# A change to a kernel

A Trainium2 kernel in raw Bass. Each change is traced through the code before it is run; then its result is given, and at the end why.

## The inputs

The reference program's inputs, by name, type and shape:

~~~text
L0_attn_x: float32 [4, 1024, 128]
L0_attn_W1: float32 [128, 256]
L0_attn_b1: float32 [256]
L0_attn_W2: float32 [128, 256]
L0_attn_b2: float32 [256]
L0_attn_conv_w: float32 [256, 4]
L0_attn_conv_b: float32 [256]
L0_attn_A_log: float32 [256, 16]
L0_attn_x_proj_w: float32 [256, 96]
L0_attn_dt_proj_w: float32 [64, 256]
L0_attn_dt_proj_b: float32 [256]
L0_attn_D_skip: float32 [256]
L0_attn_Wo: float32 [256, 128]
L0_attn_bo: float32 [128]
L0_ffn_router_w: float32 [8, 128]
L0_ffn_gate_w: float32 [8, 352, 128]
L0_ffn_up_w: float32 [8, 352, 128]
L0_ffn_down_w: float32 [8, 128, 352]
L0_c: float32 [4, 128]
L0_wmod: float32 [128, 768]
~~~

## The kernel

This version passes the check below. Parts that the changes do not touch are left out, as marked.

~~~python
from contextlib import ExitStack
import concourse.bass as bass
from concourse import mybir
fp32 = mybir.dt.float32
int32 = mybir.dt.int32
ALU = mybir.AluOpType
ACT = mybir.ActivationFunctionType
AX = mybir.AxisListType
ds = bass.ds
P = 128
BATCH, SEQ, HID = 4, 1024, 128
MLP, NSTATE, DTRANK, CONVK = 256, 16, 64, 4
EXPERTS, INTER, TOPK = 8, 352, 2
NTOK = BATCH * SEQ
HALVES = MLP // P
BANK = 512
CH = SEQ // P
SEG = SEQ // BANK
SEGS = NTOK // BANK
CS = BANK // P
STEPS = SEGS * NSTATE
# ... lines 22 to 24 left out
RING, S_SLOTS, DBU_BANKS, DA_SLOTS, C_GROUP, LAG = 6, 3, 3, 6, 4, 3
INNER = [(c * P, min(P, INTER - c * P)) for c in range(-(-INTER // P))]
NIN = len(INNER)
XS_SLOTS = 4
SHARED = BATCH - 1
def tiles_for(rows):
    return rows * TOPK * SEQ // P + EXPERTS - 1
SHARED_TILES, LAST_TILES = -(-tiles_for(SHARED) // XS_SLOTS) * XS_SLOTS, tiles_for(1)
TILES = SHARED_TILES + LAST_TILES
# ... lines 34 to 39 stand in the diff
        eng.wait_ge(signal, count)
def pool_chunks(k):
    s = k // NSTATE
    return 1 + k % 2 if s < 2 else k % 2 if s == SEGS - 1 else 1
def act_scaled(k):
    return sum(CS - pool_chunks(j) for j in range(k + 1))
def pool_scaled(k):
    return sum(pool_chunks(j) > 0 for j in range(k + 1))
# ... lines 48 to 53 stand in the diff
            return ctx.enter_context(nc.sbuf_tensor(name, shape, dt))
        def sem(name):
            return ctx.enter_context(nc.semaphore(name))
        xT = sb("xT", [P, NTOK])
        ident = sb("ident", [P, P])
# ... lines 59 to 65 stand in the diff
        w2 = sb("w2", [P, MLP])
        wo = sb("wo", [P, HALVES, HID])
        xproj = sb("xproj", [P, HALVES, PROJ])
        dtw = sb("dtw", [DTRANK, MLP])
# ... lines 70 to 82 left out
        mod = sb("mod", [P, 6, BATCH])
        modt = sb("modt", [P, 2, BATCH])
        gabo = sb("gabo", [P, BATCH])
        gahalf = sb("gahalf", [P, BATCH])
# ... lines 87 to 97 stand in the diff
        sq = [sb(f"sq{k}", [P, BANK]) for k in range(2)]
        hT = [sb(f"hT{k}", [P, HALO + BANK]) for k in range(2)]
        small = sb("small", [P, 2, 3, CS])
        u = sb("u", [P, 2, HALVES, BANK])
# ... lines 102 to 110 left out
        dA = sb("dA", [P, DA_SLOTS, BANK])
        Cb = sb("Cb", [P, 2, C_GROUP, BANK])
        ring = sb("ring", [P, RING, HALVES, BANK])
# ... lines 114 to 120 stand in the diff
        stat = sb("stat", [P, 3, CS])
        prob = sb("prob", [P, SW])
        ahead = sb("ahead", [P, SW * EXPERTS])
        chosen = sb("chosen", [P, TOPK, RW])
        both = sb("both", [P, RW + RW + EXPERTS])
        ntile = sb("ntile", [P, EXPERTS])
        firsts = sb("firsts", [P, EXPERTS])
        starts = sb("starts", [P, EXPERTS])
        ends = sb("ends", [P, EXPERTS])
# ... lines 130 to 141 stand in the diff
        expert = sb("expert", [P, TILES], int32)
        ring_all = ring[:, :, :, :].rearrange("p r a t -> p (r a t)")
        wmod = ring_all[:, 0:6 * P].rearrange("p (k m) -> p k m", k=6)
        w1 = ring_all[:, 2 * BANK:2 * BANK + MLP]
# ... lines 146 to 148 left out
        GATH_SLOTS = 16
        gath = ring_all[:, 0:GATH_SLOTS * TOPK * HID].rearrange("p (q j h) -> p q j h", j=TOPK, h=HID)
        mix = ring_all[:, GATH_SLOTS * TOPK * HID:GATH_SLOTS * TOPK * HID + CH * HID].rearrange("p (c h) -> p c h", h=HID)
# ... lines 152 to 158 stand in the diff
        both_w = tiles_of(s_all, 4 * NIN * P, 2, INTER + NIN * P)
        psum = ctx.enter_context(nc.psum_tensor("psum", [P, 8 * BANK], fp32))
        def bank(i, n=1):
            return psum[:, i * BANK:(i + n) * BANK]
        PY = bank(0, 2)
        PYc = PY.rearrange("p (c m) -> p c m", c=CS)
        FB, FA, FT = bank(5), bank(6), bank(7)
# ... lines 166 to 168 left out
        PX, PM = bank(6)[:, 0:P], bank(7)
# ... lines 170 to 175 left out
        PIECES = ["fmean", "fvar", "frstd", "u0", "u1", "gate0", "gate1", "uT0", "uT1",
                  "xproj", "bt", "dt0", "dt1", "dT0", "dT1",
                  "yT0", "yT1", "wo", "tmean", "tvar", "trstd", "logit", "rows", "prefix"]
        filled = {n: sem(f"{n}_filled") for n in PIECES}
        read = {n: sem(f"{n}_read") for n in PIECES}
        loaded = {n: sem(f"load_{n}") for n in ("c", "attn", "gateup", "down")}
        loaded_x = [sem(f"loaded_x{b}") for b in range(BATCH)]
        zeroed = sem("zeroed")
        setup = sem("setup")
        siluc_ready, mod_filled, mod_step, a_exp, corr_ready, corr_filled, const_ready = (
            sem(n) for n in ("siluc_ready", "mod_filled", "mod_step", "a_exp", "corr_ready", "corr_filled", "const_ready"))
        sq_ready, lnv_ready, y0_ready, newton, halo_ready, h_ready = (
            [sem(f"{n}{k}") for k in range(2)] for n in ("sq_ready", "lnv_ready", "y0_ready", "newton", "halo_ready", "h_ready"))
        tanh_u, u_ready, gabo_added = sem("tanh_u"), sem("u_ready"), sem("gabo_added")
        av_ready, e_ready, lw_ready, w_ready, softplus_step, delta_ready = (
            sem(n) for n in ("av_ready", "e_ready", "lw_ready", "w_ready", "softplus_step", "delta_ready"))
        c_stored, c_loaded = sem("c_stored"), [sem(f"c_loaded{k}") for k in range(2)]
# ... lines 193 to 218 stand in the diff
        block = ctx.enter_context(nc.Block())
        def cut(f):
            return slice(f * BANK, (f + 1) * BANK)
        def writes(b):
            return 16 * b * TOPK * CS
# ... lines 224 to 228 left out
        SHARED_SEGS = SHARED * SEG
# ... lines 230 to 232 left out
        def tile_schedule(eng, tile, beside, combine):
            for t in range(MIX_STEP + BATCH * CH + 4):
# ... lines 235 to 237 left out
                if t < TILES + 2:
                    rnd = min(t // XS_SLOTS, (TILES - 1) // XS_SLOTS)
# ... lines 240 to 243 left out
        def _(sp):
            sp.dma_start(cT[:, :], cT_d).then_inc(loaded["c"], 16)
            sp.dma_start(wmod, wmod_d.rearrange("h (k m) -> h k m", k=6)).then_inc(loaded["c"], 16)
            sp.dma_start(bo[:, :], bo_d).then_inc(loaded["c"], 16)
            sp.dma_start(xT[:, 0:SEQ], xT_d[:, 0:SEQ]).then_inc(loaded_x[0], 16)
            sp.dma_start(w1, w1_d).then_inc(loaded["attn"], 16)
            sp.dma_start(convb, conv_d.rearrange("d k -> (d k)").partition_broadcast(P)).then_inc(loaded["attn"], 16)
            sp.dma_start(conv[:, :, :], conv_d.rearrange("(a p) m -> p a m", p=P)).then_inc(loaded["attn"], 16)
            sp.dma_start(cols[:, :, :], cols_d.rearrange("p (k a) -> p k a", k=5)).then_inc(loaded["attn"], 16)
            sp.dma_start(A[:, :, :], alog_d.rearrange("(a p) m -> p a m", p=P)).then_inc(loaded["attn"], 16)
            sp.dma_start(w2[:, :], w2_d).then_inc(loaded["attn"], 16)
            sp.dma_start(xproj[:, :, :], xproj_d.rearrange("(a p) m -> p a m", p=P)).then_inc(loaded["attn"], 16)
            sp.dma_start(dtw[:, :], dtw_d).then_inc(loaded["attn"], 16)
            sp.dma_start(wo[:, :, :], wo_d.rearrange("(a p) m -> p a m", p=P)).then_inc(loaded["attn"], 16)
            sp.dma_start(router[:, :], router_d).then_inc(loaded["attn"], 16)
            for b in range(1, BATCH):
                sp.dma_start(xT[:, b * SEQ:(b + 1) * SEQ], xT_d[:, b * SEQ:(b + 1) * SEQ]).then_inc(loaded_x[b], 16)
            def store_rows(f):
                sp.wait_ge(read["xproj"], f + 1)
                sp.dma_start(c_rows[f * NSTATE:(f + 1) * NSTATE, :], xp[DTRANK + NSTATE:PROJ, :]).then_inc(c_stored, 16)
            def load_rows(group_):
                first = group_ * C_GROUP
                sp.wait_ge(c_stored, 16 * (first // NSTATE + 1))
                wait(sp, prod_ready, first - C_GROUP)
                sp.dma_start(Cb[:, group_ % 2, :, :].rearrange("p n t -> p (n t)"),
                             c_rows[first:first + C_GROUP, :].rearrange("n t -> (n t)").partition_broadcast(P)
                             ).then_inc(c_loaded[group_ % 2], 16)
            store_rows(0)
# ... lines 272 to 284 stand in the diff
                clear(i)
            for s in range(SEGS):
                if s + 1 < SEGS:
# ... lines 288 to 295 left out
                if s == SEGS - 1:
                    sp.wait_ge(delta_ready, SEGS * HALVES)
# ... lines 298 to 306 left out
                            clear(early + (group_ - 2) * 3 + i)
            sp.wait_ge(read["dT1"], SEGS)
            sp.wait_ge(table_cleared, 16 * CLEARS)
# ... lines 310 to 351 stand in the diff
            nc.gpsimd.memset(ones[:, :], 1.0).then_inc(setup, 1)
# ... lines 353 to 360 stand in the diff
                                    pattern=[[1, P]], channel_multiplier=-1).then_inc(setup, 1)
            nc.gpsimd.affine_select(out=before[:, :, :], in_=before[:, :, :], compare_op=ALU.is_gt, fill=0.0, base=0,
                                    pattern=[[1, EXPERTS], [-1, EXPERTS]], channel_multiplier=0).then_inc(setup, 1)
            nc.gpsimd.affine_select(out=late[:, :], in_=late[:, :], compare_op=ALU.is_gt, fill=0.0, base=HALO,
# ... lines 365 to 376 stand in the diff
                if front is not None and gap == 17:
                    pool.wait_ge(read["fmean"], front + 1)
                    nc.gpsimd.tensor_scalar(xT[:, cut(front)], xT[:, cut(front)], gabo[:, front // SEG:front // SEG + 1], None,
                                            ALU.add).then_inc(gabo_added, 1)
# ... lines 381 to 386 stand in the diff
                s, n = divmod(k, NSTATE)
                own = pool_chunks(k)
                if own:
                    if n == 0:
                        pool.wait_ge(read["bt"], s + 1)
                        pool.wait_ge(read["dT1"], s + 1)
                    wait(pool, turned_in, HALVES * (k - S_SLOTS + 1))
# ... lines 394 to 396 left out
            pool.wait_ge(mod_step, MOD_STEPS)
# ... lines 398 to 402 left out
            for k in range(STEPS):
# ... lines 404 to 407 left out
                if s % SEG == 0:
                    nc.gpsimd.tensor_copy(state[:, n, :], ring[:, k % RING, :, BANK - 1]).then_inc(kept, 1)
                    pool.wait_ge(kept, s // SEG * NSTATE + n + 1)
                group_, own = divmod(k, C_GROUP)
                pool.wait_ge(c_loaded[group_ % 2], 16 * (group_ // 2 + 1))
                nc.gpsimd.tensor_tensor(ring[:, k % RING], ring[:, k % RING],
                                        Cb[:, group_ % 2, own, :].unsqueeze(1).to_broadcast([P, HALVES, BANK]),
# ... lines 415 to 443 stand in the diff
                return nc.tensor.matmul(out, lhsT, rhs, start=start, stop=stop)
            def turn(out, block_in, start=True):
                return nc.tensor.matmul(out, block_in, ident[0:block_in.shape[0], 0:block_in.shape[0]],
                                        is_transpose=True, start=start, stop=True, skip_group_check=True)
# ... lines 448 to 561 left out
            def prefix(call):
# ... lines 563 to 565 left out
                def work(out):
                    product(out[:, 0:width], below[:, :], both[:, RW:RW + width], True, False)
                    for j in range(1, chunks + 1):
                        at = RW - j * EXPERTS
# ... lines 570 to 572 left out
            def gap_work(gap, window):
                front_, inner_, tail_ = places(gap, window)
                call = routed(window)
# ... lines 576 to 646 left out
            def gate_up(k, par):
# ... lines 648 to 653 left out
                wait(pe, inner_ready, k - 1)
                if k == 1:
                    pe.wait_ge(y_out, SEGS)
# ... lines 657 to 659 left out
            def down(k, par, e):
# ... lines 661 to 663 left out
                wait(pe, o_read, k - 1)
# ... lines 665 to 667 left out
                last.then_inc(o_filled, 1)
            def combine(m):
                h, rest = divmod(m, CH // SEG)
                if rest == 0 and 1 <= h <= BATCH * SEG:
                    h -= 1
                    wait(pe, mt_read, h)
                    pe.wait_ge(mixed, (h + 1) * (CH // SEG * TOPK))
# ... lines 675 to 677 left out
            def tile(k, par, rnd):
                if k == SHARED_TILES:
                    pe.wait_ge(table, 3)
                if k + 1 < TILES:
                    slot = (par + 1) % XS_SLOTS
# ... lines 683 to 695 stand in the diff
            def square(name, f, k):
                act.wait_ge(read[name], f + 1)
                nc.scalar.activation(sq[k][:, :], xc[k][:, :], ACT.Square).then_inc(sq_ready[k], 1)
# ... lines 699 to 704 left out
            def modulate(name, f, k):
                b = f // SEG
                act.wait_ge(read[name], f + 1)
                nc.scalar.activation(hT[k][:, HALO:HALO + BANK], xc[k][:, :], ACT.Identity, scale=mod[:, 3 * k + 1, b:b + 1],
                                     bias=mod[:, 3 * k, b:b + 1]).then_inc(h_ready[k], 1)
            def front(gap, f):
# ... lines 711 to 716 left out
                if gap == 25:
                    wait(act, filled["gate1"], f)
                    old = zeros[:, 0:HALO] if f % SEG == 0 else hT[0][:, BANK:HALO + BANK]
                    nc.scalar.copy(hT[0][:, 0:HALO], old).then_inc(halo_ready[0], 1)
                    act.wait_ge(halo_ready[0], f + 1)
                    modulate("frstd", f, 0)
                if gap in (30, 3):
                    a = int(gap == 3)
                    act.wait_ge(filled[f"u{a}"], f + 1)
                    nc.scalar.activation(u[:, f % 2, a, :], FA, ACT.Tanh, scale=0.5, bias=zhalf[:, a:a + 1]
                                         ).then_inc(read[f"u{a}"], 1)
# ... lines 728 to 737 left out
            def project(gap, f):
# ... lines 739 to 746 left out
                if gap in (13, 15):
                    a = (gap - 13) // 2
                    act.wait_ge(filled[f"dt{a}"], f + 1)
                    wait(act, delta_ready, f * HALVES)
                    nc.scalar.activation(ev[:, a, :], FB, ACT.Abs, bias=cols[:, 3, a:a + 1]).then_inc(av_ready, 1)
                    nc.scalar.activation(rv[:, a, :], FB, ACT.Relu, bias=cols[:, 3, a:a + 1]).then_inc(read[f"dt{a}"], 1)
# ... lines 753 to 759 left out
                if gap in (18, 21):
                    a = (gap - 18) // 3
                    act.wait_ge(read["dt1"], f + 1)
                    wait(act, delta_ready, f * HALVES + a)
                    nc.scalar.activation(FB, ev[:, a, :], ACT.Identity, bias=1.0).then_inc(w_ready, 1)
            def tail(gap, f):
                if gap == 6:
                    act.wait_ge(summed, NSTATE * HALVES * (f + 1))
                    nc.scalar.copy(ysb[:, :, :].rearrange("p c m -> p (c m)"), PY).then_inc(y_out, 1)
# ... lines 769 to 775 left out
            def routing(gap, f):
                if gap == 0:
                    act.wait_ge(route, f * ROUTE_STEPS + 2)
                    nc.scalar.activation(FT[:, 2 * SW:3 * SW], FT[:, SW:2 * SW], ACT.Exp).then_inc(prob_exp, 1)
                if gap == 6:
# ... lines 781 to 787 stand in the diff
                    routing(gap, window - 2)
                if tail_ is not None:
                    tail(gap, tail_)
# ... lines 791 to 794 left out
            def scale_in(k):
                s, n = divmod(k, NSTATE)
                if n == 0:
                    act.wait_ge(read["bt"], s + 1)
                    act.wait_ge(read["dT1"], s + 1)
                wait(act, turned_in, HALVES * (k - S_SLOTS + 1))
# ... lines 801 to 803 left out
            def decay(k, a):
# ... lines 805 to 807 left out
                wait(act, scanned, k * HALVES + a - DA_SLOTS + 1)
                nc.scalar.activation(dA[:, (k * HALVES + a) % DA_SLOTS, :], delta[:, s % 2, a, :], ACT.Exp,
                                     scale=A[:, a, n:n + 1]).then_inc(da_ready, 1)
            act.wait_ge(loaded["c"], 48)
            nc.scalar.activation(siluc[:, :], cT[:, :], ACT.Silu).then_inc(siluc_ready, 1)
            act.wait_ge(loaded["attn"], 16 * ATTN_LOADS)
# ... lines 814 to 820 stand in the diff
            for k in (0, 1):
                scale_in(k)
                for a in range(HALVES):
# ... lines 824 to 837 left out
            act.wait_ge(turned_in, STEPS * HALVES)
            act.wait_ge(loaded["gateup"], 32)
            act.wait_ge(group, GROUP_STEPS)
            def copy_weights(k, par):
                if k == SHARED_TILES:
                    act.wait_ge(table, 3)
                wait(act, u_filled, k - 1)
                e = act.value_load(expert[0:1, ds(k, 1)], min_val=0, max_val=EXPERTS - 1)
                nc.scalar.copy(both_w[:, par % 2, :], gateup_w[:, ds(e * 2 * INTER, INTER + NIN * P)]).then_inc(weights_copied, 1)
# ... lines 847 to 854 left out
            def combine(m):
                h, rest = divmod(m - 3, CH // SEG)
# ... lines 857 to 863 left out
        def _(dve):
# ... lines 865 to 950 left out
            def routing(gap, f):
# ... lines 952 to 973 left out
                if gap == 4:
                    at = g * SW if b == BATCH - 1 else 0
# ... lines 976 to 991 left out
            def tile_places(total, most, then):
                over = past[:, 0:EXPERTS * most].rearrange("p (e k) -> p e k", e=EXPERTS)
                shape = [P, EXPERTS, most]
# ... lines 995 to 1001 left out
            def positions(call):
# ... lines 1003 to 1006 left out
                cut_ = slice(g * CS, g * CS + chunks)
                s = [call * PLACE_STEPS]
                def then(ins):
                    ins.then_inc(place, 1)
                    s[0] = s[0] + 1
                    dve.wait_ge(place, s[0])
                total = FT[:, width:width + EXPERTS]
                slot = FT[:, 2 * RW:2 * RW + width]
                picked = FT[:, 4 * RW:4 * RW + TOPK * width].rearrange("p (j w) -> p j w", j=TOPK)
                found = FT[:, 6 * RW:6 * RW + TOPK * chunks].rearrange("p (j c) -> p j c", j=TOPK)
                dve.wait_ge(filled["prefix"], call + 1)
# ... lines 1018 to 1021 left out
                then(V.tensor_tensor(by_expert(slot), by_expert(FT[:, 0:width]),
                                     starts[:, :].unsqueeze(1).to_broadcast([P, chunks, EXPERTS]), ALU.add))
                if not last:
                    then(V.tensor_tensor(starts[:, :], starts[:, :], total, ALU.add))
                then(V.tensor_tensor(picked, chosen[:, :, 0:width], slot.unsqueeze(1).to_broadcast([P, TOPK, width]), ALU.mult))
# ... lines 1027 to 1038 stand in the diff
                V.tensor_tensor(pt, tile_f[:, 0:n].unsqueeze(2).to_broadcast(shape),
                                ends[:, :].unsqueeze(1).to_broadcast(shape), ALU.is_ge).then_inc(signal, 1)
                dve.wait_ge(signal, count + 1)
                V.reduce_sum(expert_f[:, 0:n], pt, AX.X).then_inc(signal, 1)
                dve.wait_ge(signal, count + 2)
                V.scalar_tensor_tensor(expert[:, first:first + n], expert_f[:, 0:n], float(EXPERTS - 1), zeros[:, 0:n],
# ... lines 1045 to 1051 stand in the diff
                    ins.then_inc(group, 1)
                    s[0] += 1
                    if more:
# ... lines 1055 to 1063 stand in the diff
                if gap == 10:
                    shape = [P, EXPERTS, SHARED * CH]
                    then(V.tensor_tensor(over, free[:, :].unsqueeze(2).to_broadcast(shape),
                                         tile_128[:, 0:SHARED * CH].unsqueeze(1).to_broadcast(shape), ALU.is_gt), True)
# ... lines 1068 to 1076 left out
                if gap == 14:
                    shape = [P, SHARED_TILES, EXPERTS]
# ... lines 1079 to 1082 left out
                if gap == 16:
                    then(V.scalar_tensor_tensor(expert[:, 0:SHARED_TILES], expert_f[:, :], float(EXPERTS - 1),
                                                zeros[:, 0:SHARED_TILES], ALU.min, ALU.add))
                if gap == 17:
                    then(V.tensor_tensor(pt, pt, free[:, :].unsqueeze(1).to_broadcast([P, SHARED_TILES, EXPERTS]), ALU.mult))
                if gap == 18:
# ... lines 1089 to 1103 stand in the diff
                call = routed(window)
                if 0 <= window - 2 < SEGS:
# ... lines 1106 to 1112 stand in the diff
                if inner_ is not None:
                    project(gap, inner_)
                if front_ is not None:
                    front(gap, front_)
            def scan(k, a):
                s, n = divmod(k, NSTATE)
                if a == 0:
                    wait(dve, summed, HALVES * (k - RING + 1))
                    if s % SEG:
                        dve.wait_ge(kept, s // SEG * NSTATE + n + 1)
                dve.wait_ge(turned_in, k * HALVES + a + 1)
                dve.wait_ge(da_ready, k * HALVES + a + 1)
                V.tensor_tensor_scan(ring[:, k % RING, a, :], dA[:, (k * HALVES + a) % DA_SLOTS, :], db(k, a),
                                     state[:, n, a:a + 1] if s % SEG else 0.0, ALU.mult, ALU.add).then_inc(scanned, 1)
            V.memset(mean_w[:, :], 1.0 / HID).then_inc(mod_step, 1)
            V.memset(eps[:, :], LN_EPS).then_inc(mod_step, 1)
            V.memset(half[:, :], 0.5).then_inc(mod_step, 1)
            V.memset(both[:, :], 0.0).then_inc(mod_step, 1)
            V.memset(corr_in[:, :, :], 0.0).then_inc(mod_step, 1)
# ... lines 1132 to 1155 stand in the diff
            for a in range(HALVES):
                V.tensor_scalar(Ddiag[:, a, :], ident[:, :], cols[:, 4, a:a + 1], None, ALU.mult).then_inc(mod_step, 1)
            V.tensor_scalar(b2half[:, :], cols[:, 1, :], 0.5, None, ALU.mult).then_inc(mod_step, 1)
            dve.wait_ge(mod_step, MOD_STEPS)
# ... lines 1160 to 1162 left out
            V.reduce_sum(zhalf[:, :], conv[:, :, :], AX.X).then_inc(const_ready, 1)
# ... lines 1164 to 1168 left out
            V.tensor_tensor(zhalf[:, :], zhalf[:, :], cols[:, 2, :], ALU.add).then_inc(const_ready, 1)
# ... lines 1170 to 1190 left out
            def turned(k, par):
                dve.wait_ge(xt_filled, k + 1)
                wait(dve, u_filled, k - 1)
                V.tensor_copy(xsT[:, par % 2, :], PX).then_inc(xt_read, 1)
            def tile(k, par, rnd):
                if k + 1 < TILES:
                    turned(k + 1, par + 1)
# ... lines 1198 to 1204 stand in the diff
                    dve.wait_ge(u_filled, k + 1)
                    wait(dve, o_filled, k - 1)
                    V.tensor_tensor(innerT[:, par % 2, :], silu[:, par % 2, :], PU(par)[:, 0:NIN * P], ALU.mult
                                    ).then_inc(inner_ready, 1)
            def combine(m):
                b, c = divmod(m, CH)
                if m == 0:
# ... lines 1212 to 1221 stand in the diff
                h, rest = divmod(m - 1, CH // SEG)
                if rest == 0 and 1 <= h <= BATCH * SEG:
                    h -= 1
# ... lines 1225 to 1230 left out
def kernel(**inputs):
# ... lines 1232 to 1236 left out
    at, ff = "L0_attn_", "L0_ffn_"
# ... lines 1238 to 1253 left out
    token_tables, result_tables = (
        [nc.dram_tensor(f"{name}{k}", (n, HID), mb.dt.float32, kind="Internal").ap() for k, n in enumerate(sizes)]
        for name, sizes in (("token_table", (EXPERTS * REGION + SPARE_TILES * P, LAST_TILES * P)),
                            ("result_table", (SHARED_TILES * P, LAST_TILES * P))))
# ... lines 1258 to 1260 left out
~~~

## The check

Each version is built for the chip and then run in the instruction-level simulator with its race detector on. The run must end, and the outputs must be finite and agree with the reference within bounds. A version can fail by a data race, a semaphore race, a deadlock, NaN or inf, wrong values, a read of memory that it has not written, or a refusal by the build. The simulator fills memory that was never written with NaN and refuses most reads of bytes that still belong to an earlier tile.

## Change 1, to the kernel above

~~~diff
--- before.py
+++ after.py
@@ -34,6 +34,7 @@
 REGION = SHARED * SEQ + P
 SPARE_TILES = SHARED_TILES - SHARED * TOPK * SEQ // P
 MIX_STEP = SHARED_TILES + 6
+ROW, ROW_PITCH = HID + 1, HID + 16
 TAIL_GAP, TAIL_TILES = 7, 17
 def wait(eng, signal, count):
     if not (isinstance(count, int) and count <= 0):
@@ -48,6 +49,9 @@
 def adaln_kernel(nc, xT_d, w1_d, w2_d, wo_d, xproj_d, dtw_d, alog_d, conv_d, cols_d, bo_d, router_d,
                  gate_d, up_d, down_d, cT_d, wmod_d, outT_d, xs_d, ys_d):
     c_rows = nc.dram_tensor("c_rows", (SEGS * NSTATE, BANK), fp32, kind="Internal").ap()
+    token_rows = [nc.dram_tensor(f"token_rows{k}", (n, ROW_PITCH), fp32, kind="Internal").ap()
+                  for k, n in enumerate((EXPERTS * REGION + SPARE_TILES * P, LAST_TILES * P))]
+    results = nc.dram_tensor("results", (TOPK * NTOK + P, HID), fp32, kind="Internal").ap()
     ctx = ExitStack()
     with ctx:
         def sb(name, shape, dt=fp32):
@@ -59,7 +63,7 @@
         mean_w = sb("mean_w", [P, P])
         ones = sb("ones", [P, P])
         below = sb("below", [P, P])
-        zeros = sb("zeros", [P, HID])
+        zeros = sb("zeros", [P, ROW])
         eps = sb("eps", [P, 1])
         half = sb("half", [P, 1])
         w1c = sb("w1c", [P, CONVK, MLP])
@@ -87,11 +91,11 @@
         before = sb("before", [P, EXPERTS, EXPERTS])
         tile_i = sb("tile_i", [P, SHARED_TILES], int32)
         tile_f = sb("tile_f", [P, SHARED_TILES])
+        place_i = sb("place_i", [P, TOPK * CH], int32)
+        place_f = sb("place_f", [P, TOPK, CH])
         lane_i = sb("lane_i", [P, 1], int32)
-        lane_f = sb("lane_f", [P, 1])
         tile_128 = sb("tile_128", [P, SHARED_TILES])
         region_f = sb("region_f", [P, EXPERTS])
-        region_end = sb("region_end", [P, EXPERTS])
         region_1 = sb("region_1", [P, EXPERTS])
         HALO = CONVK - 1
         xc = [sb(f"xc{k}", [P, BANK]) for k in range(2)]
@@ -114,7 +118,7 @@
         state = sb("state", [P, NSTATE, HALVES])
         ysb = sb("ysb", [P, CS, MLP])
         yg = sb("yg", [P, HALVES, BANK])
-        h2r = sb("h2r", [P, CH, HID])
+        h2r = sb("h2r", [P, TOPK, CH, ROW])
         gateup_w = sb("gateup_w", [P, EXPERTS * 2 * INTER + NIN * P - INTER])
         RW = CH * EXPERTS
         SW = CS * EXPERTS
@@ -130,12 +134,9 @@
         totals = sb("totals", [P, EXPERTS])
         pairs8 = sb("pairs8", [P, EXPERTS, EXPERTS])
         pos = sb("pos", [P, TOPK, CH], int32)
-        pos_all = sb("pos_all", [P, SHARED * TOPK, CH])
-        pos_g = sb("pos_g", [P, BATCH * TOPK * CH], int32)
         free = sb("free", [P, EXPERTS])
-        shift = sb("shift", [P, SHARED * TOPK * CH * EXPERTS])
-        moved = sb("moved", [P, SHARED * TOPK * CH])
         tile_row = sb("tile_row", [P, SHARED_TILES], int32)
+        result_at = sb("result_at", [P, 2 * XS_SLOTS], int32)
         wsel = sb("wsel", [P, BATCH, TOPK, CH])
         past = sb("past", [P, SHARED_TILES * EXPERTS])
         expert_f = sb("expert_f", [P, SHARED_TILES])
@@ -152,7 +153,7 @@
         def tiles_of(area, at, count, width=P):
             return area[:, at:at + count * width].rearrange("p (k h) -> p k h", k=count)
         front_all = uT[:, :, :].rearrange("p c m -> p (c m)")
-        xs, xsT = tiles_of(front_all, 0, XS_SLOTS), tiles_of(front_all, XS_SLOTS * P, 2)
+        xs, xsT = tiles_of(front_all, 0, XS_SLOTS, ROW), tiles_of(front_all, (XS_SLOTS + 1) * P, 2)
         ob = tiles_of(xc[0], 0, XS_SLOTS)
         s_all = S[:, :, :, :].rearrange("p r c m -> p (r c m)")
         silu, innerT = (tiles_of(s_all, 2 * k * NIN * P, 2, NIN * P) for k in range(2))
@@ -193,26 +194,27 @@
         scaled_act, scaled_pool, turned_in, da_ready, scanned, kept, prod_ready, summed, y_out, x1_ready = (
             sem(n) for n in ("scaled_act", "scaled_pool", "turned_in", "da_ready", "scanned", "kept", "prod_ready", "summed",
                              "y_out", "x1_ready"))
-        route, prob_exp, chosen_ready, pos_ready, table_cleared, rowstep, place, table, group = (
-            sem(n) for n in ("route", "prob_exp", "chosen_ready", "pos_ready", "table_cleared",
+        route, prob_exp, chosen_ready, places_ready, table_cleared, rowstep, place, table, group = (
+            sem(n) for n in ("route", "prob_exp", "chosen_ready", "places_ready", "table_cleared",
                              "rowstep", "place", "table", "group"))
         written = [sem(f"written{g}") for g in range(SEG)]
         xs_loaded = [sem(f"xs_loaded{k}") for k in range(XS_SLOTS)]
         xt_filled, xt_read, weights_copied, g_filled, u_filled, silu_ready, inner_ready, o_filled, o_read = (
             sem(n) for n in ("xt_filled", "xt_read", "weights_copied", "g_filled", "u_filled", "silu_ready", "inner_ready",
                              "o_filled", "o_read"))
-        ys_stored = [sem(f"ys_stored{k}") for k in range(XS_SLOTS)]
-        gathered = [sem(f"gathered{k}") for k in range(GATH_SLOTS)]
+        given = [sem(f"given{k}") for k in range(XS_SLOTS)]
+        places_read = sem("places_read")
+        results_loaded = [sem(f"results_loaded{k}") for k in range(GATH_SLOTS // CS)]
         mixed, mt_filled, mt_read, stored = (
             sem(n) for n in ("mixed", "mt_filled", "mt_read", "stored"))
         ATTN_LOADS = 10
         FRONT = 13
-        SETUP = 12
-        TABLE_GAP, GROUP_STEPS = 9, 17
+        SETUP = 13
+        TABLE_GAP, GROUP_STEPS = 9, 13
         CLEAR_TILES = 8
         SHARED_CLEARS = -(-(EXPERTS * REGION // P + SPARE_TILES) // CLEAR_TILES)
         CLEARS = SHARED_CLEARS + -(-LAST_TILES // CLEAR_TILES)
-        MOD_STEPS = 23
+        MOD_STEPS = 22
         CONSTS = 7
         PLACE_STEPS = 4
         ROUTE_STEPS = 10
@@ -272,13 +274,13 @@
             load_rows(0)
             load_rows(1)
             def clear(i):
-                table_, piece, tiles = (xs_d[0], i, EXPERTS * REGION // P + SPARE_TILES) if i < SHARED_CLEARS else (
-                    xs_d[1], i - SHARED_CLEARS, LAST_TILES)
+                table_, piece, tiles = (token_rows[0], i, EXPERTS * REGION // P + SPARE_TILES) if i < SHARED_CLEARS else (
+                    token_rows[1], i - SHARED_CLEARS, LAST_TILES)
                 first = piece * CLEAR_TILES
                 n = min(CLEAR_TILES, tiles - first)
-                sp.dma_start(table_[first * P:(first + n) * P, :].rearrange("(k p) h -> p k h", p=P),
-                             zeros[:, :].unsqueeze(1).to_broadcast([P, n, HID])).then_inc(table_cleared, 16)
-            sp.wait_ge(zeroed, 1)
+                sp.dma_start(table_[first * P:(first + n) * P, 0:ROW].rearrange("(k p) h -> p k h", p=P),
+                             zeros[:, :].unsqueeze(1).to_broadcast([P, n, ROW])).then_inc(table_cleared, 16)
+            sp.wait_ge(zeroed, 2)
             per_seg = NSTATE // C_GROUP
             early = SHARED_CLEARS - 2 * per_seg * 3
             for i in range(early):
@@ -310,42 +312,41 @@
             for g in range(SEG):
                 sp.wait_ge(written[g], writes(SHARED))
             sp.wait_ge(group, GROUP_STEPS)
-            rounds, shared_rounds = -(-TILES // XS_SLOTS), SHARED_TILES // XS_SLOTS
-            def load(i, k, shared):
-                t = i * XS_SLOTS + k
+            def load(t):
+                shared = t < SHARED_TILES
                 row = (sp.value_load(tile_row[0:1, ds(t, 1)], min_val=0, max_val=EXPERTS * REGION + (SPARE_TILES - 1) * P)
                        if shared else (t - SHARED_TILES) * P)
-                if not isinstance(i, int) or i > 0:
-                    sp.wait_ge(xt_filled, t + (1 - XS_SLOTS))
-                sp.dma_start(xs[:, k, :], xs_d[1 - shared][ds(row, P), :]).then_inc(xs_loaded[k], 16)
-            for k in range(XS_SLOTS):
-                load(0, k, True)
-            def store(i, k, shared):
-                t = i * XS_SLOTS + k
-                sp.wait_ge(o_read, t + 1)
-                sp.dma_start(ys_d[1 - shared][ds((t if shared else t - SHARED_TILES) * P, P), :], ob[:, k, :]
-                             ).then_inc(ys_stored[k], 16)
-            for k in range(XS_SLOTS):
-                load(1, k, True)
-            cuts = [0, shared_rounds - 2, shared_rounds, rounds - 3]
-            for first, end in zip(cuts, cuts[1:]):
-                if first == shared_rounds - 2:
+                wait(sp, xt_filled, t - XS_SLOTS + 1)
+                wait(sp, places_read, t - XS_SLOTS + 1)
+                sp.dma_start(xs[:, t % XS_SLOTS, :], token_rows[1 - shared][ds(row, P), 0:ROW]).then_inc(xs_loaded[t % XS_SLOTS], 16)
+            def load_results(h):
+                at = h % (GATH_SLOTS // CS)
+                wait(sp, mixed, TOPK * CS * (h - GATH_SLOTS // CS + 1))
+                for j in range(TOPK):
+                    first = j * NTOK + h * BANK
+                    sp.dma_start(gath[:, at * CS:(at + 1) * CS, j, :],
+                                 results[first:first + BANK, :].rearrange("(c p) h -> p c h", p=P)).then_inc(results_loaded[at], 16)
+            def results_given(tiles):
+                for k in range(XS_SLOTS):
+                    sp.wait_ge(given[k], 16 * len(range(k, tiles, XS_SLOTS)))
+            for t in range(TILES):
+                if t == SHARED_TILES:
                     for g in range(SEG):
                         sp.wait_ge(written[g], writes(BATCH))
-                for i in range(first, end):
-                    for k in range(XS_SLOTS):
-                        load(i + 2, k, first < shared_rounds - 2)
-                        store(i, k, first < shared_rounds)
-            for t in range((rounds - 3) * XS_SLOTS, TILES):
-                i, k = divmod(t, XS_SLOTS)
-                if t + 2 * XS_SLOTS < TILES:
-                    load(i + 2, k, False)
-                store(i, k, False)
-            for k in range(XS_SLOTS):
-                sp.wait_ge(ys_stored[k], 16 * len(range(k, TILES, XS_SLOTS)))
+                load(t)
+                if t == SHARED_TILES + 8:
+                    results_given(SHARED_TILES)
+                    sp.wait_ge(summed, STEPS * HALVES)
+                    for h in range(GATH_SLOTS // CS):
+                        load_results(h)
+                if t in (SHARED_TILES + 16, SHARED_TILES + 20):
+                    load_results((t - SHARED_TILES) // CS)
+            results_given(TILES)
+            for h in range(SHARED_SEGS, SEGS):
+                load_results(h)
         @block.gpsimd
         def _(pool):
-            nc.gpsimd.memset(zeros[:, :], 0.0).then_inc(zeroed, 1)
+            nc.gpsimd.memset(zeros[:, 0:HID], 0.0).then_inc(zeroed, 1)
             nc.gpsimd.memset(ident[:, :], 0.0).then_inc(setup, 1)
             nc.gpsimd.memset(below[:, :], 1.0).then_inc(setup, 1)
             nc.gpsimd.memset(before[:, :, :], 1.0).then_inc(setup, 1)
@@ -353,8 +354,9 @@
             nc.gpsimd.memset(late[:, :], 1.0).then_inc(setup, 1)
             nc.gpsimd.memset(gateup_w[:, EXPERTS * 2 * INTER:], 0.0).then_inc(setup, 1)
             nc.gpsimd.iota(tile_i[:, :], pattern=[[1, SHARED_TILES]], base=0, channel_multiplier=0).then_inc(setup, 1)
+            nc.gpsimd.iota(place_i[:, :], pattern=[[NTOK, TOPK], [P, CH]], base=0, channel_multiplier=1).then_inc(setup, 1)
             nc.gpsimd.iota(lane_i[:, :], pattern=[[1, 1]], base=0, channel_multiplier=1).then_inc(setup, 1)
-            pool.wait_ge(setup, 8)
+            pool.wait_ge(setup, 9)
             nc.gpsimd.affine_select(out=ident[:, :], in_=ident[:, :], compare_op=ALU.not_equal, fill=1.0, base=0,
                                     pattern=[[-1, P]], channel_multiplier=1).then_inc(setup, 1)
             nc.gpsimd.affine_select(out=below[:, :], in_=below[:, :], compare_op=ALU.is_gt, fill=0.0, base=0,
@@ -365,12 +367,20 @@
                                     pattern=[[-1, CONVK]], channel_multiplier=-1).then_inc(setup, 1)
             def scatter(b, c):
                 for j in range(TOPK):
-                    nc.gpsimd.indirect_dma_start(xs_d[int(b == BATCH - 1)],
+                    nc.gpsimd.indirect_dma_start(token_rows[int(b == BATCH - 1)][:, 0:ROW],
                                                  bass.IndirectOffsetOnAxis(ap=pos[:, j, c:c + 1], axis=0),
-                                                 h2r[:, c, :], None).then_inc(written[c // CS], 16)
+                                                 h2r[:, j, c, :], None).then_inc(written[c // CS], 16)
+            def add_places(call, f):
+                b, g = divmod(f, SEG)
+                cut_ = slice(0, CH) if call == SHARED_SEGS else slice(g * CS, (g + 1) * CS)
+                for half_ in range(SEG) if call == SHARED_SEGS else (g,):
+                    wait(pool, written[half_], writes(b))
+                nc.gpsimd.tensor_scalar(h2r[:, :, cut_, HID], place_f[:, :, cut_], float(b * SEQ), None, ALU.add
+                                        ).then_inc(places_ready, 1)
             def scatter_ready(call, f):
                 pool.wait_ge(table_cleared, 16 * CLEARS if call == SHARED_SEGS else 16 * SHARED_CLEARS)
-                pool.wait_ge(pos_ready, call + 1)
+                pool.wait_ge(read["prefix"], call + 1)
+                pool.wait_ge(places_ready, call + 1)
                 pool.wait_ge(read["rows"], f + 1)
             def gap_work(gap, window):
                 front, _, _ = places(gap, window)
@@ -381,6 +391,7 @@
                 f = routed(window)
                 if f is not None and f < SHARED_SEGS and gap in (9, 14, 20, 26):
                     if gap == 9:
+                        add_places(f, f)
                         scatter_ready(f, f)
                     scatter(f // SEG, f % SEG * CS + (9, 14, 20, 26).index(gap))
             def scale_in(k):
@@ -415,29 +426,29 @@
                                         ALU.mult).then_inc(prod_ready, 1)
                 gap_work(2 * n, s)
                 gap_work(2 * n + 1, s)
-            scatter_ready(SHARED_SEGS, SEGS - 1)
-            for c in range(CH):
-                pool.wait_ge(o_filled, TAIL_TILES + 2 * c)
-                scatter(BATCH - 1, c)
-            for g in range(SEG):
-                pool.wait_ge(written[g], writes(BATCH))
-            pool.wait_ge(summed, STEPS * HALVES)
-            for b in range(BATCH):
-                shared = b < SHARED
-                if b in (0, SHARED):
-                    for k in range(XS_SLOTS):
-                        pool.wait_ge(ys_stored[k], 16 * len(range(k, SHARED_TILES if shared else TILES, XS_SLOTS)))
-                    pool.wait_ge(group, GROUP_STEPS)
-                    pool.wait_ge(read["prefix"], SHARED_SEGS + 1)
-                for c in range(CH):
-                    if shared:
-                        pool.wait_ge(o_filled, min(SHARED_TILES + b * CH + c, TILES))
-                    wait(pool, mixed, TOPK * (b * CH + c + 1 - GATH_SLOTS))
-                    for j in range(TOPK):
-                        i = (b * TOPK + j) * CH + c
-                        nc.gpsimd.indirect_dma_start(gath[:, (b * CH + c) % GATH_SLOTS, j, :], None, ys_d[1 - shared],
-                                                     bass.IndirectOffsetOnAxis(ap=pos_g[:, i:i + 1], axis=0)
-                                                     ).then_inc(gathered[(b * CH + c) % GATH_SLOTS], 16)
+            def read_places(t):
+                slot, rnd = t % XS_SLOTS, t // XS_SLOTS
+                pool.wait_ge(xs_loaded[slot], 16 * (rnd + 1))
+                wait(pool, given[slot], 16 * (rnd - 1))
+                nc.gpsimd.tensor_copy(result_at[:, t % (2 * XS_SLOTS):t % (2 * XS_SLOTS) + 1], xs[:, slot, HID:ROW]
+                                      ).then_inc(places_read, 1)
+            add_places(SHARED_SEGS, SEGS - 1)
+            for t in range(2):
+                read_places(t)
+            for t in range(TILES):
+                if t + 2 < TILES:
+                    read_places(t + 2)
+                c, rest = divmod(t - TAIL_TILES - 1, 3)
+                if rest == 0 and 0 <= c < CH:
+                    if c == 0:
+                        scatter_ready(SHARED_SEGS, SEGS - 1)
+                    scatter(BATCH - 1, c)
+                pool.wait_ge(places_read, t + 1)
+                pool.wait_ge(o_read, t + 1)
+                nc.gpsimd.indirect_dma_start(results,
+                                             bass.IndirectOffsetOnAxis(ap=result_at[:, t % (2 * XS_SLOTS):t % (2 * XS_SLOTS) + 1],
+                                                                       axis=0),
+                                             ob[:, t % XS_SLOTS, :], None).then_inc(given[t % XS_SLOTS], 16)
         @block.tensor
         def _(pe):
             def product(out, lhsT, rhs, start=True, stop=True):
@@ -683,13 +694,13 @@
                     extra = 1 if par + 1 == XS_SLOTS else 0
                     pe.wait_ge(xs_loaded[slot], 16 * (rnd + extra + 1))
                     wait(pe, xt_read, k + 1)
-                    turn(PX, xs[:, slot, :]).then_inc(xt_filled, 1)
+                    turn(PX, xs[:, slot, 0:HID]).then_inc(xt_filled, 1)
                 if k < TILES:
                     gate_up(k, par)
                 if 0 <= k - 1 < TILES:
                     down(k - 1, par - 1, pe.value_load(expert[0:1, ds(k - 1, 1)], min_val=0, max_val=EXPERTS - 1))
             pe.wait_ge(xs_loaded[0], 16)
-            turn(PX, xs[:, 0, :]).then_inc(xt_filled, 1)
+            turn(PX, xs[:, 0, 0:HID]).then_inc(xt_filled, 1)
             tile_schedule(pe, tile, beside, combine)
         @block.scalar
         def _(act):
@@ -781,7 +792,9 @@
                     b, g = divmod(f, SEG)
                     act.wait_ge(filled["rows"], f + 1)
                     wait(act, written[g], writes(b))
-                    nc.scalar.copy(h2r[:, g * CS:(g + 1) * CS, :].rearrange("p c h -> p (c h)"), FT).then_inc(read["rows"], 1)
+                    nc.scalar.copy(h2r[:, :, g * CS:(g + 1) * CS, 0:HID],
+                                   FT.rearrange("p (c h) -> p c h", c=CS).unsqueeze(1).to_broadcast([P, TOPK, CS, HID])
+                                   ).then_inc(read["rows"], 1)
             def gap_work(gap, window):
                 front_, inner_, tail_ = places(gap, window)
                 if 0 <= window - 2 < SEGS:
@@ -814,7 +827,7 @@
             nc.scalar.activation(A[:, :, :], A[:, :, :], ACT.Exp).then_inc(a_exp, 1)
             act.wait_ge(mod_step, MOD_STEPS)
             act.wait_ge(const_ready, CONSTS)
-            act.wait_ge(zeroed, 1)
+            act.wait_ge(zeroed, 2)
             for window in (-2, -1):
                 for gap in range(GAPS):
                     gap_work(gap, window)
@@ -1027,12 +1040,9 @@
                 then(V.reduce_sum(found, picked.rearrange("p j (c e) -> p j c e", e=EXPERTS), AX.X))
                 for half_ in range(SEG) if last else (g,):
                     wait(dve, written[half_], writes(b))
-                V.tensor_copy(pos[:, :, cut_], found).then_inc(pos_ready, 1)
+                V.tensor_copy(pos[:, :, cut_], found).then_inc(read["prefix"], 1)
                 if last:
-                    V.tensor_copy(pos_g[:, SHARED * TOPK * CH:].rearrange("p (j c) -> p j c", j=TOPK), found).then_inc(read["prefix"], 1)
                     experts_of(SHARED_TILES, LAST_TILES, table, 0)
-                else:
-                    V.tensor_copy(pos_all[:, b * TOPK:(b + 1) * TOPK, cut_], found).then_inc(read["prefix"], 1)
             def experts_of(first, n, signal, count):
                 shape = [P, n, EXPERTS]
                 pt = past[:, 0:n * EXPERTS].rearrange("p (k e) -> p k e", e=EXPERTS)
@@ -1045,7 +1055,7 @@
                                        ALU.min, ALU.add).then_inc(signal, 1)
                 return pt
             def shared_table(gap):
-                s = [{9: 0, 10: 1, 11: 3, 12: 5, 13: 6, 14: 7, 15: 8, 16: 9, 17: 10, 18: 11, 19: 12, 20: 13, 21: 14, 22: 15}[gap]]
+                s = [{9: 0, 10: 1, 11: 3, 12: 5, 13: 6, 14: 7, 15: 8, 16: 9, 17: 10, 18: 11, 19: 12}[gap]]
                 if s[0]:
                     dve.wait_ge(group, s[0])
                 def then(ins, more=False):
@@ -1055,9 +1065,6 @@
                         dve.wait_ge(group, s[0])
                 over = past[:, 0:EXPERTS * SHARED * CH].rearrange("p (e k) -> p e k", e=EXPERTS)
                 pt = past[:, 0:SHARED_TILES * EXPERTS].rearrange("p (k e) -> p k e", e=EXPERTS)
-                n = SHARED * TOPK * CH
-                kept_at = pos_all[:, :, :].rearrange("p j c -> p (j c)")
-                sh = shift[:, :].rearrange("p (k e) -> p k e", e=EXPERTS)
                 if gap == 9:
                     dve.wait_ge(read["prefix"], SHARED_SEGS)
                     then(V.tensor_tensor(free[:, :], starts[:, :], region_f[:, :], ALU.subtract))
@@ -1089,15 +1096,6 @@
                     then(V.reduce_sum(expert_f[:, :], pt, AX.X))
                 if gap == 19:
                     then(V.tensor_tensor(tile_row[:, :], tile_128[:, :], expert_f[:, :], ALU.add))
-                if gap == 20:
-                    shape = [P, n, EXPERTS]
-                    then(V.tensor_tensor(sh, kept_at.unsqueeze(2).to_broadcast(shape),
-                                         region_end[:, :].unsqueeze(1).to_broadcast(shape), ALU.is_ge))
-                if gap == 21:
-                    then(V.tensor_tensor(sh, sh, free[:, :].unsqueeze(1).to_broadcast([P, n, EXPERTS]), ALU.mult))
-                if gap == 22:
-                    then(V.reduce_sum(moved[:, :], sh, AX.X), True)
-                    then(V.tensor_tensor(pos_g[:, 0:n], kept_at, moved[:, :], ALU.subtract))
                     assert s[0] == GROUP_STEPS, s
             def gap_work(gap, window):
                 front_, inner_, tail_ = places(gap, window)
@@ -1106,7 +1104,7 @@
                     routing(gap, window - 2)
                 if call is not None and gap == 7:
                     positions(call)
-                if window == SEGS - 1 and TABLE_GAP <= gap < TABLE_GAP + 14:
+                if window == SEGS - 1 and TABLE_GAP <= gap < TABLE_GAP + 11:
                     shared_table(gap)
                 if tail_ is not None:
                     tail(gap, tail_)
@@ -1132,24 +1130,24 @@
             dve.wait_ge(setup, SETUP)
             V.tensor_copy(tile_f[:, :], tile_i[:, :]).then_inc(mod_step, 1)
             V.tensor_scalar(tile_128[:, :], tile_i[:, :], float(P), None, ALU.mult).then_inc(mod_step, 1)
-            V.tensor_scalar(region_end[:, :], tile_i[:, 1:EXPERTS + 1], float(REGION), None, ALU.mult).then_inc(mod_step, 1)
             V.memset(region_1[:, :], float(REGION)).then_inc(mod_step, 1)
-            V.tensor_copy(lane_f[:, :], lane_i[:, :]).then_inc(mod_step, 1)
+            V.tensor_copy(place_f[:, :, :], place_i[:, :].rearrange("p (j c) -> p j c", j=TOPK)).then_inc(mod_step, 1)
+            V.tensor_scalar(zeros[:, HID:ROW], lane_i[:, :], float(TOPK * NTOK), None, ALU.add).then_inc(zeroed, 1)
             V.tensor_scalar(region_f[:, :], tile_i[:, 0:EXPERTS], float(REGION), None, ALU.mult).then_inc(mod_step, 1)
             V.tensor_scalar(starts[:, :], tile_i[:, 0:EXPERTS], float(REGION), None, ALU.mult).then_inc(mod_step, 1)
             dve.wait_ge(mod_filled, 1)
             V.tensor_copy(mod[:, :, :], bank(4)[:, 0:6 * BATCH].rearrange("p (k b) -> p k b", k=6)).then_inc(mod_step, 1)
-            dve.wait_ge(mod_step, 13)
+            dve.wait_ge(mod_step, 12)
             gates = mod[:, 2:6:3, :]
             V.tensor_scalar(modt[:, :, :], gates, -1.0, 0.25, ALU.mult, ALU.max).then_inc(mod_step, 1)
-            dve.wait_ge(mod_step, 14)
+            dve.wait_ge(mod_step, 13)
             V.tensor_tensor(modt[:, :, :], modt[:, :, :], gates, ALU.max).then_inc(mod_step, 1)
             V.tensor_scalar(mod[:, 1:5:3, :], mod[:, 1:5:3, :], 1.0, None, ALU.add).then_inc(mod_step, 1)
+            dve.wait_ge(mod_step, 15)
+            V.tensor_scalar(gates, gates, 0.0, 2.0, ALU.is_ge, ALU.mult).then_inc(mod_step, 1)
             dve.wait_ge(mod_step, 16)
-            V.tensor_scalar(gates, gates, 0.0, 2.0, ALU.is_ge, ALU.mult).then_inc(mod_step, 1)
+            V.scalar_tensor_tensor(gates, gates, -1.0, modt[:, :, :], ALU.add, ALU.mult).then_inc(mod_step, 1)
             dve.wait_ge(mod_step, 17)
-            V.scalar_tensor_tensor(gates, gates, -1.0, modt[:, :, :], ALU.add, ALU.mult).then_inc(mod_step, 1)
-            dve.wait_ge(mod_step, 18)
             V.tensor_scalar(gabo[:, :], mod[:, 2, :], bo[:, 0:1], None, ALU.mult).then_inc(mod_step, 1)
             V.tensor_scalar(gahalf[:, :], mod[:, 2, :], 0.5, None, ALU.mult).then_inc(mod_step, 1)
             dve.wait_ge(loaded["attn"], 16 * ATTN_LOADS)
@@ -1198,7 +1196,7 @@
                 if 0 <= k - 2 < TILES:
                     slot = (par - 2) % XS_SLOTS
                     dve.wait_ge(o_filled, k - 1)
-                    wait(dve, ys_stored[slot], 16 * (rnd + (-1 if par < 2 else 0)))
+                    wait(dve, given[slot], 16 * (rnd + (-1 if par < 2 else 0)))
                     V.tensor_copy(ob[:, slot, :], PO(par)).then_inc(o_read, 1)
                 if k < TILES:
                     dve.wait_ge(silu_ready, k + 1)
@@ -1212,10 +1210,11 @@
                     dve.wait_ge(prod_ready, STEPS)
                     dve.wait_ge(summed, STEPS * HALVES)
                 if b < BATCH:
+                    at = m % GATH_SLOTS // CS
                     wait(dve, mt_filled, (m - CH) // (CH // SEG) + 1)
-                    dve.wait_ge(gathered[m % GATH_SLOTS], 16 * TOPK * (m // GATH_SLOTS + 1))
-                    V.tensor_scalar(mix[:, c, :], gath[:, m % GATH_SLOTS, 0, :], wsel[:, b, 0, c:c + 1], None, ALU.mult
-                                    ).then_inc(mixed, 1)
+                    dve.wait_ge(results_loaded[at], 16 * TOPK * (m // GATH_SLOTS + 1))
+                    V.tensor_tensor(mix[:, c, :], gath[:, m % GATH_SLOTS, 0, :], wsel[:, b, 0, c:c + 1].to_broadcast([P, HID]),
+                                    ALU.mult).then_inc(mixed, 1)
                     dve.wait_ge(mixed, 2 * m + 1)
                     V.scalar_tensor_tensor(mix[:, c, :], gath[:, m % GATH_SLOTS, 1, :], wsel[:, b, 1, c:c + 1],
                                            mix[:, c, :], ALU.mult, ALU.add).then_inc(mixed, 1)
~~~

### Trace

1. Hunks in order.
- Constants `ROW=129`, `ROW_PITCH=144`. DRAM `token_rows` and `results` (2*4096+128 = 8320 rows) replace `xs_d` and `ys_d`.
- `zeros` grows to 129 columns. `place_i`, `place_f` and `result_at` are new. `h2r` becomes [P,2,8,129]. `lane_f`, `region_end`, `pos_all`, `pos_g`, `shift` and `moved` go.
- `xs` pitch is 129, `xsT` starts at 640.
- Semaphores `places_ready`, `given`, `places_read` and `results_loaded` come; `pos_ready`, `ys_stored` and `gathered` go. SETUP 13, GROUP_STEPS 13, MOD_STEPS 22.
- SP: clears 129 columns, loads tiles, loads results densely.
- Pool: an extra iota, `add_places`, and a scatter of results per tile.
- PE reads `0:HID`. ACT copies rows twice. DVE drops the shift steps and waits on `given` and `results_loaded`.

2. Constants. `tiles_for(3)` = 48+7 = 55, so SHARED_TILES = 56; LAST_TILES = 16+7 = 23; TILES = 79; MIX_STEP = 62; SHARED_SEGS = 6.

3. Setup counts. Six memsets and three iotas give 9, matching `pool.wait_ge(setup, 9)`; four affine_selects give 13. `mod_step`: 5 memsets, then tile_f, tile_128, region_1, place_f, region_f, starts = 11, and the mod copy = 12, matching the wait for 12. Then 13; 14 and 15; 16; 17; gabo and gahalf 19; Ddiag 21; b2half 22 = MOD_STEPS. Every printed wait agrees.

4. `zeroed` is raised by Pool (columns 0:128) and by DVE (column 128, after `setup` 13). Can one raise satisfy the wait of 2? No, each engine raises once, so SP and ACT at `wait_ge(zeroed, 2)` see both. The DVE raise comes before its `mod_filled` wait, so SP is not held in a circle. Uses of `zeros` in left-out lines cannot be judged.

5. Group steps: gap 9 starts at 0, 10 at 1, up to 19 at 12; one instruction at gap 19 gives 13. The window range `TABLE_GAP + 11` ends at gap 19. The assert now stands under gap 19 and holds.

6. `uT` area. `xs` takes 4*129 = 516 floats, `xsT` covers 640 to 896. The view is "p c m", and uT's declaration is left out; with CS*MLP = 1024 it fits. `xs` and `xsT` do not overlap each other.

7. Who writes `h2r`? ACT writes columns 0:128 of both j copies from FT, a three-free-dim broadcast read, after `written[g]` reaches `writes(b)`. Pool writes column 128 in `add_places` after the same wait. The bytes are disjoint. `place_f` is ready by Pool's `wait_ge(mod_step, MOD_STEPS)`. `scatter_ready` waits `read["prefix"]`, `places_ready` and `read["rows"]`, so the DMA sees all three writers. For the last batch `places_ready` reaches 7 = SHARED_SEGS+1, and both halves wait for 16*3*8 = 384.

8. `read["prefix"]` is now on the copy into `pos`. Does PE get FT too early? That copy is DVE's last read of FT, and the earlier reads of FT precede it on the same strict FIFO. `pos` itself is guarded by `written[half_]`.

9. Slot reuse in `xs`. `load(t)` waits `xt_filled >= t-3` and `places_read >= t-3`: t=4 waits 1 and 1, t=64 waits 61 and 61. Both readers of tile t-4 are finished. `result_at` has 8 slots; `read_places(8)` has rnd=2 and waits `given[0] >= 16`, so tile 0's DMA has ended. `ob` slot: DVE at k=6 (par=2, rnd=1) waits `given[0] >= 16`, tile 0. At k=8 (par=0, rnd=2) it writes tile 6 and waits `given[2] >= 16*1`, tile 2. Only one DMA is in flight per `given` semaphore, so 16 increments mean landed.

10. Can Pool and SP lock? Pool at t reads places of t+2 before giving t. That needs `load(t+2)`, which needs `places_read >= t-1` and `xt_filled >= t-1`; Pool has already read t+1, and PE's earlier turns need only tiles already loaded. DVE at step t+2 needs `given` of t-4. No circle. SP at t=56 waits for all last-batch scatters; Pool issues c=0 at t=18 and c=7 at t=39, before it needs tile 56 at t=54. `table_cleared` is complete before SP's loop.

11. Results loads. After `load(64)` SP waits for tiles 0..55 given and for `summed`, then issues h=0..3. DVE's first combine, near step 62, needs them; tile 55 is copied at DVE step 57, and `load(64)` needs `xt_filled` 61, reached by PE step 59. It closes. At t=72, h=4 waits `mixed >= 8` (m=0..3, near step 65, tiles up to 66). At t=76, h=5 waits 16 (m up to 7, near step 69). Batch 3's h=6 and h=7 follow `results_given(79)` and wait 24 and 32. DVE's count 32*(m//16+1) matches two DMAs per h, with slot m%16//4 = h%4. The wait on `mixed` orders reuse. `gath` aliases `ring`, whose last PE reads are covered by `summed >= STEPS*HALVES`.

12. Contents of `results`. Row j*4096 + b*1024 + c*128 + p is stored as fp32 (exact), travels with the token, and becomes int32 in `result_at`. Each real pair yields one distinct row, so rows 0..8191 are all written before being read, and the dense read `first = j*NTOK + h*BANK` names the same rows. Padding rows hold 8192+lane; the regions start at multiples of 128 (REGION 3200), so lanes in a tile are distinct and no index repeats within one DMA, as the Trainium skill's DMA page requires for a scatter.

13. Across tiles, padding repeats: two partly empty or empty tiles close together both write row 8192+lane. Is that ordered? `given` orders tile t only behind tile t-4 at most (through `ob` reuse); tiles t and t+1 can be in flight together, and the Trainium skill says DMAs through one engine are not ordered. So this is a true unordered write-write to DRAM. Nobody reads rows 8192..8319, so no value depends on it. Whether the race detector resolves indirect rows this finely is not shown by the code. It stays open.

14. Indirect scatter into `token_rows[...][:, 0:ROW]`: the index must step 144, the tensor's pitch, not 129. The clear and the tile load use slices of the same tensor. How the builder forms the step is not printed; the Trainium skill does not say.

15. Operands. Pool touches only SBUF. `tensor_copy` fp32 to int32 of [P,1] is plain. DVE's `tensor_tensor` with a broadcast scalar has both inputs starting in quadrant 0. Space: `h2r` adds 4160 bytes, place tables 128, against about 2200 removed, net near 2 KiB; the total cannot be formed.

16. Weighing. Counts, slots and waits close. The riskiest new access is the per-tile scatter into `results`; `given` and `results_given` order it before its readers. The remaining exposure is the overlapping write of spare rows (a race if it is checked by row), then the row pitch of the scatter. The forecast is a pass, with a data race as the main alternative.

Verdict before the run: it passes the check (chance of passing: 69 in 100).

### Result

The version was refused by the build.

~~~text
AssertionError: indirect_dma_start: the indexed AP [[144, 26624], [1, 129]] (in_ when in_offset is given, out when out_offset is given) must be contiguous. The chip reads each indexed row at base + index * (product of the sizes after the offset axis) and ignores the AP's strides. Index a contiguous view instead, for example flatten the tensor and multiply the indices by the real row stride.
  line 347, in adaln_kernel: @block.gpsimd
  line 428, in _: gap_work(2 * n + 1, s)
  line 396, in gap_work: scatter(f // SEG, f % SEG * CS + (9, 14, 20, 26).index(gap))
  line 370, in scatter: nc.gpsimd.indirect_dma_start(token_rows[int(b == BATCH - 1)][:, 0:ROW],
~~~

## Trying a fix

Step 14 of the trace raised this fault: the out view `token_rows[...][:, 0:ROW]` is [[144, 26624], [1, 129]], where 144 is `ROW_PITCH`, but the chip steps 129 per index. Setting `ROW_PITCH` to `ROW` makes both tables contiguous for clears, scatters and loads; `results` already is, at 128 columns.

~~~diff
--- before.py
+++ after.py
@@ -35,5 +35,5 @@
 SPARE_TILES = SHARED_TILES - SHARED * TOPK * SEQ // P
 MIX_STEP = SHARED_TILES + 6
-ROW, ROW_PITCH = HID + 1, HID + 16
+ROW, ROW_PITCH = HID + 1, HID + 1
 TAIL_GAP, TAIL_TILES = 7, 17
 def wait(eng, signal, count):
~~~

Each index now advances 129 elements in a table whose rows are 129 elements apart, so scatter, clear and load name the same bytes. Rows start at multiples of 516 bytes, which are element-aligned for fp32, and no SBUF space or count changes. The main remaining risk is the one of step 13: neighbouring tiles may both write the spare rows of `results`, and the race detector may see that. A pass is somewhat more likely than not. Chance of passing: 62 in 100.

The patched version failed with a data race.

~~~text
RaceCondition: Single-core race (core 0)
WRITE(results) without proper synchronization with prior op WRITE(results) that updates given0 to 224, but this WRITE only waited on given0 >= 208. Both are SDMA packets (numbered per (queue, engine) ring, over the whole run, in the order their producers registered them): prior is packet #116 on SWDGE queue 0 (qPoolDynamic) engine 11; current is packet #117 on SWDGE queue 0 (qPoolDynamic) engine 11: same ring (engine 11), but no packet from #116 up to (not including) #117 carries DMB or WB, and a bit on the later packet itself orders nothing before it. Remedy: DMB or WB on the earlier packet ( [cut]
[cut]
~~~

### A second try, on top of the first

The run shows the first cause was right: the build accepts the scatter, and a second fault now shows. The printed part of the message, which is cut, names two writes of `results`. The prior one raises `given0` to 224 = 16 * 14, hence tile 52; the current write waited only for 208, tile 48, and likely belongs to tile 53. Step 13 left this open: empty tiles all carry 8192 + lane, and reuse of `ob` orders tile t only behind tile t-4. The Pool scatter per tile, added by the change, lacks an order between neighbours; being in one ring does not order two writes. A wait for the preceding tile's `given` before each scatter supplies it, and covers every pair of tiles, the last batch included.

~~~diff
--- before.py
+++ after.py
@@ -446,4 +446,5 @@
                 pool.wait_ge(places_read, t + 1)
                 pool.wait_ge(o_read, t + 1)
+                wait(pool, given[(t - 1) % XS_SLOTS], 16 * ((t - 1) // XS_SLOTS + 1))
                 nc.gpsimd.indirect_dma_start(results,
                                              bass.IndirectOffsetOnAxis(ap=result_at[:, t % (2 * XS_SLOTS):t % (2 * XS_SLOTS) + 1],
~~~

For tile 53 the new wait is `given[0] >= 224`, exactly the missing increment; tile 0 gives a count of 0 and waits for nothing. The awaited DMA is already issued and needs nothing from Pool's later work, so no circle forms, and no raise count changes. Each scatter now starts after all earlier ones have landed. The risk left is an unseen fault in the result loads or the final mixing, which the failed run may not have reached. Chance of passing: 80 in 100.

The patched version passed the check.

The check's pass confirms both patches; the patched version was not run on a chip. The first cures the row mismatch and gives up the wider pitch. The second cures the race but adds more order than needed: it also holds back scatters of tiles whose rows differ, and gives up the overlap of up to four of them. Spare rows of their own for any four neighbouring tiles would also do. That the current write is tile 53's stays likely.

## Why change 1 failed

The rule comes from the assertion: the chip addresses an indexed row by the product of the sizes after the offset axis and ignores the strides. Before the change the scatter took the whole of `xs_d[...]`, unsliced, so no column slice could part row from pitch.

The runs showed a second rule: two DMAs that write the same DRAM rows need a completion wait between them, even if nobody reads those rows. Before the change each tile had its own rows in `ys_d`.

On a chip. The build refuses this version, so no program exists and nothing reaches a chip.

The trace in hindsight. Step 14 reached the right line and the right numbers, then closed on "How the builder forms the step is not printed", and step 16 ranked it behind a race. What it did not weigh was the contrast with the other operands: `[:, 0:ROW]` on a tensor of width `ROW_PITCH` was the only indexed DRAM operand whose row width differed from its pitch; `results` and the old scatter's table are indexed whole. That contrast was printed, though the rule itself appears in the message. Step 15 checked operand legality but left this one out.

The exposure in step 13 was real, and the first try's run showed that the detector does object. The step had found the distance of four tiles and the shared rows `8192+lane`, but set them against the lack of a reader. A race check does not ask whether a value depends on the bytes, so the finding should have turned the forecast to a failure. Step 16's "Counts, slots and waits close" is false for the same reason: no wait stood between these writes.

To carry over. When a change gives a DRAM table padded rows, compare the pitch with the product of the sizes after the offset axis in every `indirect_dma_start` on it. A column slice that makes them differ is refused, even where a plain DMA takes the same slice. Where such scatters send padding to spare rows, count how many can be in flight together: those need either rows of their own or a wait between them, even if nobody reads the rows.
